# A change to a kernel

A Trainium2 kernel in raw Bass. Each change is traced through the code before it is run; then its result is given, and at the end why.

## The inputs

From the reference program:

~~~python
kernel_name = 'mk_macaron_d1_jaxref_r8_b0f5b7'
~~~

The reference program's inputs, by name, type and shape:

~~~text
L0_attn_x: float32 [16, 256, 128]
L0_attn_W_attn: float32 [128, 384]
L0_attn_b_attn: float32 [384]
L0_attn_W_proj: float32 [128, 128]
L0_attn_b_proj: float32 [128]
L0_ffn_Wg: float32 [16, 128]
L0_ffn_bg: float32 [16]
L0_ffn_Wgu: float32 [16, 128, 256]
L0_ffn_bgu: float32 [16, 256]
L0_ffn_Wd: float32 [16, 128, 128]
L0_ffn_bd: float32 [16, 128]
~~~

## The kernel

This version passes the check below. Parts that the changes do not touch are left out, as marked.

~~~python
from contextlib import ExitStack
import numpy as np
import concourse.bass as bass
from concourse import mybir
F32 = mybir.dt.float32
F32R = mybir.dt.float32r
BF16 = mybir.dt.bfloat16
I32 = mybir.dt.int32
U32 = mybir.dt.uint32
ALU = mybir.AluOpType
ACT = mybir.ActivationFunctionType
AX = mybir.AxisListType
P = 128
B, T, C = 16, 256, 128
N = B * T
NT = N // P
# ... lines 17 to 22 stand in the diff
QSIDE = NQ // SIDES
TSIDE = NT // SIDES
REGION = N // SIDES + P
TILES = TSIDE * TOPK + E
TABW = 2 * TILES
LAST = C - 1
UNROLL = 8
DUOS = UNROLL // 2
TURNS = TILES // UNROLL
PAIRS = TILES // 2
# ... lines 33 to 38 left out
H, D = 16, 8
SCALE = D ** -0.5
GRP = 4
QT = T // P
HALF = P // 2
PARTS = HALF // D
QUARTER = P // 4
MAXP = 2
# ... lines 47 to 52 stand in the diff
K_Z, K_MQ, K_MK = 338, 466, 594
K_SEL = 722
K_EW = K_SEL + GRP * P
K_W = K_EW + E
# ... lines 57 to 77 left out
class Chain:
    def __init__(self, eng, sem):
        self.eng, self.sem, self.count, self.turns = eng, sem, 0, 0
    def mark(self, ins):
        ins.then_inc(self.sem, 1)
        self.count += 1
        return self.count + self.turns
    def wait(self, value=None):
        self.eng.wait_ge(self.sem, self.count + self.turns if value is None else value)
# ... lines 87 to 93 left out
def build_block(nc, x, w_g, g_last, w_gu, up_last, w_d, b_d, attn_last, b_proj, w_attn, w_proj, konst, out):
    ctx = ExitStack()
    with ctx:
# ... lines 97 to 100 left out
        banks = ctx.enter_context(nc.psum_tensor("banks", [P, 8, 512], F32))
        bank = [banks[:, i, :] for i in range(8)]
# ... lines 103 to 107 left out
        kc = sb("konst_sb", [P, K_W])
        ident = kc[:, K_ID:K_ID + P]
        tri = sb("tri", [P, P], BF16)
        ones = sb("ones", [P, P], BF16)
        utri = sb("utri", [E, 2 * E], BF16)
# ... lines 113 to 121 left out
        VW = 6 * 2 * D
# ... lines 123 to 136 left out
        macc = sb("macc", [P, NQ + SIDES, E], BF16)
        msum = sb("msum", [P, NQ, E])
        gap = sb("gap", [P, NT])
# ... lines 140 to 145 left out
        wts = sb("wts", [P, TOPK, NT])
        cnt = sb("cnt", [E, P])
        cntr = sb("cntr", [E, P])
        ntile = sb("ntile", [E, P], BF16)
        cum = sb("cum", [P, 2 * E])
        delta = sb("delta", [P, SIDES, E])
# ... lines 152 to 196 left out
        def merged(f, q):
            return f == 1 and q < MERGED
        def rows_of(f, q):
            at = NT * C + q * QUAD * C if f == 0 else SLOTS * QT * GRP * VW + 3 * GRP * P + q * QUAD * C
            if at + QUAD * C > NT * TOPK * C:
                return last_row
            return by_token[:, at:at + QUAD * C].rearrange("p (n c) -> p n c", c=C)
        def before(q):
# ... lines 205 to 219 stand in the diff
        s_x = [sem(f"s_x{i}") for i in range(NQ)]
        s_bias3 = sem("s_bias3")
        s_setup = sem("s_setup")
# ... lines 223 to 226 left out
        s_rstd = sem("s_rstd")
        s_xn = sem("s_xn")
        s_xnTp = sem("s_xnTp")
        s_xnT = sem("s_xnT")
        s_logit = sem("s_logit")
        s_mask = sem("s_mask")
        s_rank = sem("s_rank")
        s_pos = sem("s_pos")
        s_scat = [sem(f"s_scat{g}") for g in range(SIDES)]
        s_count = sem("s_count")
        s_ntile = sem("s_ntile")
        s_cum = sem("s_cum")
        s_table = sem("s_table")
        s_tab = sem("s_tab")
        s_zero = sem("s_zero")
        s_wts = sem("s_wts")
# ... lines 243 to 259 left out
        s_read = sem("s_read")
# ... lines 261 to 277 left out
        a_s = sem("a_s")
# ... lines 279 to 300 left out
        def stack_pair(sp, turn, half):
            x = turn * 2 + half
            first = isinstance(x, int)
# ... lines 304 to 326 left out
        def _(sp):
# ... lines 328 to 343 left out
            sp.dma_start(rows_dram[0:SIDES * E * REGION, :].rearrange("(r w) c -> w r c", w=REGION)[0:P, :, :],
                         zeros[:, :].unsqueeze(1).to_broadcast([P, SIDES * E, C])).then_inc(s_zero, 16)
# ... lines 346 to 348 left out
            def table_of(p):
                g = p % SIDES
                sp.wait_ge(s_table, p + 1)
                for k in range(2):
                    sp.dma_start(tab[0:1, g, k * TILES:(k + 1) * TILES], tabc[0:TILES, k:k + 1]).then_inc(s_tab, 16)
                sp.wait_ge(s_tab, 32 * (p + 1))
# ... lines 355 to 359 left out
            def load_turn(p, t):
                for k in range(DUOS):
                    if k % 2 == 0:
# ... lines 363 to 368 stand in the diff
            for f in range(2):
                first, second = 2 * f, 2 * f + 1
                if f == 1:
                    stack_rest(sp)
                table_of(first)
                if f == 0:
# ... lines 375 to 382 stand in the diff
                if f == 0:
                    stack_pair(sp, 0, 0)
# ... lines 385 to 389 left out
        def _(pool):
# ... lines 391 to 393 left out
            def stored(p):
                for k in range(DUOS):
                    pool.wait_ge(s_store[k], 16 * TURNS * (p + 1))
                pool.wait_ge(s_tilepos, p + 1)
            def gather(q, to, done, those, paces=None):
                for j in those:
                    if paces is not None:
                        pool.wait_ge(*paces[j])
                    c = q * QUAD * TOPK + j
                    pool.indirect_dma_start(
                        out=to[:, j, :], out_offset=None,
                        in_=results_dram[q // QSIDE], in_offset=bass.IndirectOffsetOnAxis(ap=tilepos[:, c:c + 1], axis=0)).then_inc(done, 16)
# ... lines 406 to 433 left out
            def root(f, group, lo, hi):
                pool.wait_ge(s_veps, f * len(GROUPS) + group + 1)
                ts = slice(lo * QUAD, hi * QUAD)
                nc.gpsimd.tensor_tensor(rstd[:, ts], veps[:, ts], neghalf[:, ts], ALU.pow).then_inc(s_rstd, 1)
            def scatter(f, those, paces=None):
                for j in those:
                    q, c = j // (QUAD * TOPK), j
                    if j % (QUAD * TOPK) == 0:
                        pool.wait_ge(s_pos, f * NQ + q + 1)
                    if paces is not None:
                        pool.wait_ge(*paces[j - those[0]])
                    pool.indirect_dma_start(
                        out=rows_dram, out_offset=bass.IndirectOffsetOnAxis(ap=posi[:, c:c + 1], axis=0),
                        in_=rows_of(f, q)[:, j // TOPK % QUAD, :], in_offset=None).then_inc(s_scat[q // QSIDE], 16)
            def of_quads(lo, hi):
                return range(lo * QUAD * TOPK, hi * QUAD * TOPK)
            for f in range(2):
                if f == 0:
# ... lines 452 to 460 left out
                    every = range(QUAD * TOPK)
# ... lines 462 to 467 left out
                    gather_pair(1, every[4:8], of_second)
                    combine(1)
                    root_of_pair(1)
# ... lines 471 to 516 stand in the diff
                        paces = [(s_y, 3 * PAIRS + 4 + (q * QUAD * TOPK + j) * 2 // 3) for j in range(QUAD * TOPK)] if q < QSIDE else None
                        gather(q, last_results[:, q * QUAD * TOPK:(q + 1) * QUAD * TOPK, :], s_got[q], range(QUAD * TOPK), paces)
        def attention_scalar(act, router):
            def evac_xT(x, at=7):
                act.wait_ge(a_Tp, x + 1)
                nc.scalar.activation(xaT[:, :], bank[at][:, :], ACT.Identity).then_inc(a_xT, 1)
            def take(which, x, at=7):
                act.wait_ge(a_made[which], x + 1)
                beyond_first(act, a_low[which], x)
                nc.scalar.activation(rest[which][:, :], bank[at][:, :], ACT.Identity).then_inc(a_taken[which], 1)
            def high(which, x):
                act.wait_ge(a_taken[which], x + 1)
                beyond_first(act, a_spread[which], x * 48)
                nc.scalar.activation(parts[which][:, 0, :], rest[which][:, :], ACT.Identity).then_inc(a_high[which], 1)
            def evac_v(x, half, at=7):
                act.wait_ge(a_v, x + 1)
                to = vz_pairs[:, half * 4 * QT * GRP:(half + 1) * 4 * QT * GRP, 0:3:2, 0:D]
                nc.scalar.activation(to, bank[at][:, :].rearrange("p (a j d) -> p a j d", j=2, d=D), ACT.Identity).then_inc(a_vs, 1)
            def evac_max(t, s):
# ... lines 536 to 538 left out
                nc.scalar.activation(mT[:, s % 2, :], bank[7][:, 0:QT * P], ACT.Identity, scale=-1.0).then_inc(a_mT, 1)
            def exp(t, s):
                n = t * UNITS + s
                act.wait_ge(a_st, n + 1)
                nc.scalar.activation(pT[:, s % 2, :],
                                     banks[:, 3:6, :].rearrange("p a q -> p (a q)"), ACT.Exp, scale=SCALE).then_inc(a_exp, 1)
# ... lines 545 to 551 left out
            def first_pair(p, t, k):
# ... lines 553 to 597 left out
        def _(act):
            def evac_xn(f, q):
                act.wait_ge(s_xnTp, f * NQ + q + 1)
                if merged(f, q):
# ... lines 602 to 610 stand in the diff
                if f == 0:
# ... lines 612 to 622 stand in the diff
                held = {}
                def copy_weights(p, t, k):
# ... lines 625 to 633 left out
                def evac_x(p, t, k):
                    act.wait_ge(s_xTp, p * PAIRS + (t * DUOS + (k + 1)))
                    nc.scalar.activation(xT[:, k % 2, :], bank[k % 2][:, 0:2 * P], ACT.Identity).then_inc(s_xT, 1)
                def sigmoid(p, t, k):
                    act.wait_ge(s_gu, p * PAIRS + (t * DUOS + (k + 1)))
                    nc.scalar.activation(sig[:, k % 2, :, :].rearrange("p n f -> p (n f)"), bank[2 + k % 2][:, 0:2 * P],
                                         ACT.Sigmoid, scale=ALPHA).then_inc(s_sig, 1)
# ... lines 641 to 647 stand in the diff
            def settle():
                ch.wait()
                ch.mark(nc.vector.memset(spare[:, :], 0.0))
            def stats(x):
                dve.wait_ge(a_comb, x + 1)
                ch.mark(nc.vector.memset(spare3[:, :], 0.0))
                for i in range(QUAD):
                    ch.mark(nc.vector.bn_stats(a_st6[:, i, :], row(x, i)))
            def moments():
# ... lines 657 to 659 left out
                ch.wait()
                nc.vector.tensor_scalar(a_ve[:, :], a_mv[:, :, 1], EPS, None, ALU.add).then_inc(a_veps, 1)
            def normalise(x):
                dve.wait_ge(a_rstd, x + 1)
                beyond_first(dve, a_Tp, x)
                if isinstance(x, int) and x == 0:
                    nc.vector.memset(xa[:, :, LAST:C], 1.0)
                for i in range(QUAD):
                    last = nc.vector.tensor_scalar(xa[:, i, 0:LAST], row(x, i)[:, 0:LAST], a_mv[:, i, 0:1], a_rs[:, i:i + 1], ALU.subtract, ALU.mult)
                last.then_inc(a_xn, 1)
# ... lines 670 to 704 left out
            def first_pair(p, t, k):
# ... lines 706 to 756 left out
        def _(dve):
            ch = Chain(dve, s_vec)
            def setup():
                dve.wait_ge(s_const, 48)
                nc.vector.tensor_copy(tri[:, :], kc[:, K_TRI:K_TRI + P]).then_inc(s_setup, 1)
# ... lines 762 to 767 left out
                nc.vector.tensor_copy(mask_k[:, :], kc[:, K_MK:K_MK + P]).then_inc(s_asetup, 1)
                nc.vector.memset(ysum[:, :], 1.0).then_inc(a_ysum, 1)
                nc.vector.memset(xs[:, 0:QT, :], 0.0).then_inc(s_asetup, 1)
                nc.vector.tensor_copy(select[:, :, :].rearrange("p a k -> p (a k)"), kc[:, K_SEL:K_SEL + GRP * P]).then_inc(s_asetup, 1)
                ch.mark(nc.vector.memset(mparts_wide[:, :, :], 0.0))
            for f in range(2):
                def stats(q):
                    if f == 0:
                        dve.wait_ge(s_x[q], 16)
                    else:
                        dve.wait_ge(a_x2, 2 * q + 3)
                    for t in range(QUAD * q, QUAD * q + QUAD):
                        ch.mark(nc.vector.bn_stats(st6[:, t, :], xr[:, t, :]))
                    ch.wait()
                    for t in range(QUAD * q, QUAD * q + QUAD):
                        ch.mark(nc.vector.bn_aggr(mv[:, t, :], st6[:, t, :]))
                def variances(q0, q1):
# ... lines 785 to 797 stand in the diff
                    last.then_inc(s_xn, 1)
                reads = {}
                def read(q, what, ins):
                    if merged(f, q):
                        ins.then_inc(s_read, 1)
# ... lines 803 to 805 left out
                def after_read(q, what):
                    if merged(f, q):
                        dve.wait_ge(s_read, reads[what, q])
                    else:
                        ch.wait()
                def read_logits(q):
                    dve.wait_ge(s_logit, f * NQ + q + 1)
                    read(q, "logits", nc.vector.tensor_copy(lg[:, q, :, :], logits_bank(f, q).rearrange("p (n e) -> p n e", n=QUAD)))
                def top2(q):
                    ts = slice(QUAD * q, QUAD * q + QUAD)
                    after_read(q, "logits")
                    for i in range(QUAD):
                        ch.mark(nc.vector.max(mx[:, QUAD * q + i, :], lg[:, q, i, :]))
                    ch.wait()
                    for i in range(QUAD):
                        ch.mark(nc.vector.max_index(mi[:, QUAD * q + i, :], mx[:, QUAD * q + i, :], lg[:, q, i, :]))
                    ch.mark(nc.vector.tensor_tensor(gap[:, ts], mx[:, ts, 0], mx[:, ts, 1], ALU.subtract))
                    ch.wait()
                    ch.mark(nc.vector.tensor_copy(mif[:, ts, :], mi[:, ts, 0:TOPK]))
                    ch.wait()
                    ch.mark(nc.vector.tensor_tensor(
                        oh[:, ts, :, :].rearrange("p n k e -> p (n k) e"),
                        kc[:, K_E:K_E + E].unsqueeze(1).to_broadcast([P, QUAD * TOPK, E]),
                        mif[:, ts, :].rearrange("p n k -> p (n k)").unsqueeze(2).to_broadcast([P, QUAD * TOPK, E]), ALU.is_equal))
                    ch.wait()
                    ch.mark(nc.vector.tensor_tensor(mask[:, ts, :], oh[:, ts, 0, :], oh[:, ts, 1, :], ALU.add))
                    ch.wait()
                    ch.mark(nc.vector.tensor_reduce(msum[:, q, :], mask[:, ts, :].rearrange("p n e -> p e n"), AX.X, ALU.add))
                    ch.wait()
                    nc.vector.tensor_tensor(macc[:, before(q) + 1, :], macc[:, before(q), :], msum[:, q, :], ALU.add).then_inc(s_mask, 1)
                def read_ranks(q):
                    dve.wait_ge(s_rank, f * NQ + q + 1)
                    read(q, "ranks", nc.vector.tensor_tensor(rank[:, q, :, :], ranks_bank(f, q).rearrange("p (n e) -> p n e", n=QUAD),
                                                             kc[:, K_BASE + q // QSIDE * E:K_BASE + (q // QSIDE + 1) * E].unsqueeze(1).to_broadcast([P, QUAD, E]), ALU.add))
                def positions(q):
                    after_read(q, "ranks")
                    for k in range(TOPK):
                        ch.mark(nc.vector.tensor_tensor(
                            rsel[:, q, :, :].rearrange("p (n k) e -> p n k e", k=TOPK)[:, :, k, :],
                            oh[:, QUAD * q:QUAD * q + QUAD, k, :], rank[:, q, :, :], ALU.mult))
                    ch.wait()
                    cs = slice(QUAD * TOPK * q, QUAD * TOPK * (q + 1))
                    ch.mark(nc.vector.tensor_reduce(posf[:, cs], rsel[:, q, :, :], AX.X, ALU.add))
                    ch.wait()
                    nc.vector.tensor_copy(posi[:, cs], posf[:, cs]).then_inc(s_pos, 1)
                def split_biases():
                    dve.wait_ge(s_bias3, 16)
                    ch.mark(nc.vector.tensor_copy(bias_hi[:, :], bias_in[:, :]))
                    ch.wait()
                    ch.mark(nc.vector.tensor_tensor(bias_in[:, :], bias_in[:, :], bias_hi[:, :], ALU.subtract))
                    ch.wait()
                    ch.mark(nc.vector.tensor_copy(bias_mid[:, :], bias_in[:, :]))
                    ch.wait()
                    ch.mark(nc.vector.tensor_tensor(bias_in[:, :], bias_in[:, :], bias_mid[:, :], ALU.subtract))
                    ch.wait()
# ... lines 861 to 883 stand in the diff
                    ch.wait()
                    ch.mark(nc.vector.tensor_tensor(hot[:, :], below[:, E:2 * E], below[:, 0:E], ALU.subtract))
                    ch.mark(nc.vector.tensor_scalar(rowof[:, :], delta[:, p % SIDES, :], -1.0, kc[:, K_ROW128:K_ROW128 + 1], ALU.mult, ALU.add))
                    ch.wait()
                    ch.mark(nc.vector.tensor_tensor(tmp2[:, 0, :], hot[:, :], kc[:, K_EW:K_EW + E], ALU.mult))
                    ch.mark(nc.vector.tensor_tensor(tmp2[:, 1, :], hot[:, :], rowof[:, :], ALU.mult))
                    ch.wait()
                    ch.mark(nc.vector.tensor_reduce(tabf[:, :], tmp2[:, :, :], AX.X, ALU.add))
# ... lines 892 to 897 stand in the diff
                    moved = rsel[:, g * QSIDE:(g + 1) * QSIDE, :, :].rearrange("p q a e -> p (q a) e")
                    ch.mark(nc.vector.tensor_tensor(moved, oh[:, g * TSIDE:(g + 1) * TSIDE, :, :].rearrange("p n k e -> p (n k) e"),
                                                    delta[:, g, :].unsqueeze(1).to_broadcast([P, TSIDE * TOPK, E]), ALU.mult))
                    ch.wait()
                    ch.mark(nc.vector.tensor_reduce(ofs[:, :], moved, AX.X, ALU.add))
                    ch.wait()
                    nc.vector.tensor_tensor(tilepos[:, cs], ofs[:, :], posf[:, cs], ALU.add).then_inc(s_tilepos, 1)
# ... lines 905 to 912 left out
                if f == 0:
                    first_pair, units = attention_vector(dve, ch, router, in_tiles)
# ... lines 915 to 923 left out
                    for q in range(NQ):
# ... lines 925 to 938 left out
                        if q == QSIDE - 1:
                            table(0)
# ... lines 941 to 962 stand in the diff
                    gated, ups = (buf[:, k % 2, :, :].rearrange("p n f -> p (n f)") for buf in (sig, upc))
                    ch.mark(nc.vector.scalar_tensor_tensor(out=gated, in0=gu[:, 0:2 * P], scalar=LIMIT, in1=gated, op0=ALU.min, op1=ALU.mult))
                    ch.mark(nc.vector.tensor_scalar(ups, gu[:, 2 * P:4 * P], LIMIT, -LIMIT, ALU.min, ALU.max))
                    ch.wait()
                    nc.vector.scalar_tensor_tensor(out=gT[:, k, :], in0=ups, scalar=1.0, in1=gated, op0=ALU.add, op1=ALU.mult).then_inc(s_gated, 1)
                held = {}
                def evac_y(p, t, k):
# ... lines 970 to 972 left out
                    if key not in held:
                        held[key] = registers(nc, dve, tab[0:1, p % SIDES, bass.ds(t * UNROLL + k // 2 * 4, 4)], (E - 1) * WB)
                    beyond_first(dve, s_store[k], p * TURNS * 16 + t * 16)
                    dve.wait_ge(s_y, p * PAIRS + (t * DUOS + (k + 1)))
                    for i in range(2):
# ... lines 978 to 992 stand in the diff
                        for t in range(q * QUAD, (q + 1) * QUAD):
                            ins = nc.vector.scalar_tensor_tensor(out=xr[:, t, :], in0=last_results[:, t * TOPK + k, :],
                                                                 scalar=wts[:, k, t:t + 1], in1=xr[:, t, :], op0=ALU.mult, op1=ALU.add)
                            if k < TOPK - 1:
                                ch.mark(ins)
                        if k < TOPK - 1:
                            ch.wait()
                    ins.then_inc(s_comb, 1)
        def attention_tensor(pe, router):
# ... lines 1002 to 1006 left out
            def project(which, x, at=7):
                if which == 0:
                    pe.wait_ge(a_xT, x + 1)
                nc.tensor.matmul(bank[at][:, :], w_in[:, which * C:(which + 1) * C], xaT[:, :], start=True, stop=True).then_inc(a_made[which], 1)
# ... lines 1011 to 1097 left out
            def weigh_values(t, s):
# ... lines 1099 to 1104 left out
                for kt in range(QT):
                    for g in range(GRP):
                        slot = slot_of(s, g)
                        at = slot // 2 * 6 * D + slot % 2 * 2 * D
# ... lines 1109 to 1135 left out
            def first_pair(p, t, k):
# ... lines 1137 to 1154 left out
            def bank7_read(t, s):
                steps = Steps(t, s)
                for step, sem_read in ((steps.q, a_taken[0]), (steps.k, a_taken[1]), (steps.v, a_vs), (steps.x, a_xT)):
                    if step is not None:
                        pe.wait_ge(sem_read, step + 1)
                if steps.divide is not None:
                    pe.wait_ge(a_yn, steps.divide + 2)
                if steps.project is not None:
# ... lines 1163 to 1171 stand in the diff
            def unit(t, s):
                t0, s0 = t, s
                t, s = t + s // UNITS, s % UNITS
# ... lines 1175 to 1199 left out
                if steps.project is not None:
                    channels_first(steps.project)
                if s0 > 0:
# ... lines 1203 to 1209 stand in the diff
                scores(0, 0)
                scores(0, 1)
                for k in range(DUOS):
                    pe.wait_ge(s_ysb[k], 2 * TURNS)
# ... lines 1214 to 1224 left out
        def _(pe):
            pe.wait_ge(s_const, 48)
            pe.wait_ge(s_setup, 2)
            for f in range(2):
                def transposes(q):
# ... lines 1230 to 1236 stand in the diff
                def logits(q):
                    pe.wait_ge(s_xnT, f * NQ + q + 1)
                    if q >= 2:
                        pe.wait_ge(s_mask, f * NQ + q - 1)
                    for i in range(QUAD):
                        last = nc.tensor.matmul(logits_bank(f, q)[:, i * E:(i + 1) * E], xnT_of(f, q)[:, i * P:(i + 1) * P], wg[:, :],
                                                start=True, stop=True)
                    last.then_inc(s_logit, 1)
                def ranks(q):
                    pe.wait_ge(s_mask, f * NQ + q + 1)
                    if q >= 2:
                        pe.wait_ge(s_pos, f * NQ + q - 1)
                    o = ranks_bank(f, q)
                    nc.tensor.matmul(o, tri[:, :], mask[:, QUAD * q:QUAD * q + QUAD, :].rearrange("p n e -> p (n e)"), start=True, stop=False)
                    for i in range(QUAD - 1):
                        n = QUAD - 1 - i
                        nc.tensor.matmul(o[:, (i + 1) * E:].rearrange("p (n e) -> p n e", n=n), ones[:, :],
                                         mask[:, QUAD * q + i, :].unsqueeze(1).to_broadcast([P, n, E]), start=False, stop=False)
# ... lines 1255 to 1283 stand in the diff
                    for i in range(2):
                        last = nc.tensor.transpose(bank[k % 2][:, i * P:(i + 1) * P], xt[:, 2 * k + i, :], ident)
                    last.then_inc(s_xTp, 1)
                def gate_up(p, t, k):
                    pe.wait_ge(s_w, p * PAIRS + (t * DUOS + (k + 1)))
                    pe.wait_ge(s_xT, p * PAIRS + (t * DUOS + (k + 1)))
                    beyond_first(pe, s_gated, p * PAIRS + (t * DUOS + (k - 1)))
                    for i in range(2):
                        for which in range(2):
                            for h in range(2):
                                at = which * 2 * P + i * P
# ... lines 1295 to 1298 left out
                def down(p, t, k):
                    pe.wait_ge(s_gated, p * PAIRS + (t * DUOS + (k + 1)))
                    beyond_first(pe, s_ysb[(k + 2) % DUOS], p * TURNS + (t + k // 2))
                    for i in range(2):
                        for h in range(2):
                            last = nc.tensor.matmul(bank[6 + k % 2][h * HALF:(h + 1) * HALF, i * C:(i + 1) * C],
# ... lines 1305 to 1311 stand in the diff
        b = t * SLOTS + v
        last = isinstance(t, int) and t == TURNS_A - 1
        half = v // 2
        self.half = 1 - half
# ... lines 1316 to 1348 left out
def attention_units(unit):
    unit(0, 0)
    for n in range(TURNS_A * UNITS - 1):
# ... lines 1352 to 1358 stand in the diff
def beyond_first(eng, sem, value):
    if not isinstance(value, int) or value > 0:
        eng.wait_ge(sem, value)
def expert_passes(eng, f, *steps, chain=None, hook=None):
    def slot(p, t, k):
        for behind, step in steps:
            pair = k - behind
            turn, k2 = t + pair // DUOS, pair % DUOS
# ... lines 1367 to 1373 left out
        if hook and isinstance(t, int):
            hook(p, t, k)
    def turn(p, t):
        for k in range(DUOS):
# ... lines 1378 to 1383 stand in the diff
            if chain:
                chain[0].begin(t - 2, chain[1] * DUOS)
            turn(p, t)
# ... lines 1387 to 1424 left out
~~~

## The check

Each version is built for the chip and then run in the instruction-level simulator with its race detector on. The run must end, and the outputs must be finite and agree with the reference within bounds. A version can fail by a data race, a semaphore race, a deadlock, NaN or inf, wrong values, a read of memory that it has not written, or a refusal by the build. The simulator fills memory that was never written with NaN and refuses most reads of bytes that still belong to an earlier tile.

## Change 1, to the kernel above

~~~diff
--- before.py
+++ after.py
@@ -17,6 +17,7 @@
 QUAD = 4
 NQ = NT // QUAD
 GROUPS = ((0, 1), (1, 2), (2, 4), (4, 8))
+GROUPS_2 = ((0, 2), (2, 4), (4, 5), (5, 6), (6, 7), (7, 8))
 MERGED = NQ - 2
 E, TOPK, F = 16, 2, 128
 SIDES = 2
@@ -47,6 +48,7 @@
 SLOTS = 4
 UNITS = SLOTS * GRP
 TURNS_A = B // SLOTS
+ROUTED_FROM = TURNS_A * UNITS - 20
 K_ID, K_TRI = 0, 128
 K_E, K_BASE, K_ROW, K_ROW128 = 256, 272, 304, 305
 K_U = 306
@@ -205,15 +207,24 @@
             return q + q // QSIDE
         def xnT_of(f, q):
             return xT.rearrange("p a c -> p (a c)") if merged(f, q) else xnT[:, q % 2, :]
+        def turn_bank(f, q):
+            return bank[7] if merged(f, q) else bank[4 + q % 2] if f == 1 else bank[q % 2]
         def logits_bank(f, q):
-            return bank[7][:, 0:QUAD * E] if merged(f, q) else bank[2 + q % 2][:, 0:QUAD * E]
+            return turn_bank(f, q)[:, 0:QUAD * E] if f == 1 else bank[2 + q % 2][:, 0:QUAD * E]
         def ranks_bank(f, q):
-            return bank[7][:, QUAD * E:2 * QUAD * E] if merged(f, q) else bank[4 + q % 2][:, 0:QUAD * E]
-        def router_at(n, step):
-            q, later = divmod(n - ROUTER_UNIT[step], 2 * GRP)
-            return q if later == 0 and 0 <= q < MERGED else None
+            return turn_bank(f, q)[:, QUAD * E:2 * QUAD * E] if f == 1 else bank[4 + q % 2][:, 0:QUAD * E]
+        def counts_bank(p):
+            return (bank[6], bank[6], bank[7][:, P:], bank[4][:, P:])[p]
+        def cum_bank(p):
+            return bank[7][:, 0:2 * E] if p < SIDES else counts_bank(p)[:, P + E:P + 3 * E]
+        def router_step(n, first):
+            q, odd = divmod(n - ROUTED_FROM - first, 2)
+            return q if not odd and 0 <= q < MERGED else None
+        def first_table(n, step):
+            return n == ROUTED_FROM + (13, 15)[step]
         def reads_until(n):
-            return sum(2 * GRP * q + ROUTER_UNIT[step] <= n for q in range(MERGED) for step in ("logits", "ranks"))
+            return sum(ROUTED_FROM + 2 * q + first <= n for q in range(MERGED) for first in (3, 5)) + \
+                2 * (n >= ROUTED_FROM + 13) + (n >= ROUTED_FROM + 15)
         last_results = by_token.rearrange("p (n c) -> p n c", c=C)
         s_const = sem("s_const")
         s_wexp = sem("s_wexp")
@@ -363,6 +374,10 @@
                         rows = registers(nc, sp, tab[0:1, p % SIDES, bass.ds(t * UNROLL + (TILES + 2 * k), 4)], SIDES * E * REGION)
                     load(p, t, k, rows)
             def experts(p):
+                if p == SIDES:
+                    for t in range(1, TURNS):
+                        load_turn(p, t)
+                    return
                 load_turn(p, 1)
                 with sp.Fori(2, TURNS) as t:
                     load_turn(p, t)
@@ -375,8 +390,11 @@
                     sp.wait_ge(s_zero, 16)
                 sp.wait_ge(s_scat[0], 16 * TOPK * TSIDE * (f + 1))
                 load_turn(first, 0)
-                table_of(second)
+                if f == 0:
+                    table_of(second)
                 experts(first)
+                if f == 1:
+                    table_of(second)
                 sp.wait_ge(s_scat[1], 16 * TOPK * TSIDE * (f + 1))
                 load_turn(second, 0)
                 experts(second)
@@ -471,46 +489,40 @@
                     gather_pair(2, every, [(s_y, 2 * PAIRS)] * len(every))
                     combine(2)
                     parts_of(0, 1)
-                    scattered = [0]
                     for half in range(B // 2):
                         n = 2 * GRP * half
                         x, y = half + 1, half + 3
                         paces = [(a_st, n + u) for u in (1, 3, 4, 5, 6, 7, 8, 8)]
-                        between = [(a_s, n + u) for u in (7, 8, 9, 10)]
                         def move(those):
                             if y < B // 2:
                                 gather_pair(y, those, paces)
-                            elif half >= 5:
-                                scatter(1, range(scattered[0], scattered[0] + len(those)), paces[those[0]:those[0] + len(those)])
-                                scattered[0] += len(those)
-                        def scatter_between(i):
-                            if half >= 3 and between[i][1] <= B // 2 * 2 * GRP:
-                                scatter(1, range(scattered[0], scattered[0] + 1), between[i:i + 1])
-                                scattered[0] += 1
                         move(every[0:1])
                         if x < B // 2:
                             parts_of(1, x)
                         move(every[1:2])
                         if x + 1 < B // 2:
                             root_of_pair(x + 1)
-                        move(every[2:3])
-                        scatter_between(0)
-                        move(every[3:4])
-                        scatter_between(1)
-                        move(every[4:5])
-                        if 0 < half <= MERGED:
-                            root(1, half - 1, half - 1, half)
-                        scatter_between(2)
+                        move(every[2:5])
+                        if half == 5:
+                            root(1, 0, *GROUPS_2[0])
                         move(every[5:6])
                         if x + 1 < B // 2:
                             parts_of(0, x + 1)
-                        scatter_between(3)
+                        if half == 5:
+                            root(1, 1, *GROUPS_2[1])
                         move(every[6:8])
                         if y < B // 2:
                             combine(y)
+                        if half == 6:
+                            root(1, 2, *GROUPS_2[2])
+                            scatter(1, of_quads(0, 2))
+                            root(1, 3, *GROUPS_2[3])
+                            scatter(1, of_quads(2, 5))
+                            root(1, 4, *GROUPS_2[4])
+                            scatter(1, of_quads(5, 6))
                 else:
-                    root(1, MERGED, MERGED, NQ)
-                    scatter(1, range(scattered[0], NQ * QUAD * TOPK))
+                    root(1, 5, *GROUPS_2[5])
+                    scatter(1, of_quads(6, 8))
                     for q in range(NQ):
                         if q % QSIDE == 0:
                             stored(SIDES + q // QSIDE)
@@ -602,9 +614,9 @@
                     act.wait_ge(s_logit, f * NQ + q)
                 elif q >= 2:
                     act.wait_ge(s_logit, f * NQ + q - 1)
-                nc.scalar.activation(xnT_of(f, q), bank[7] if merged(f, q) else bank[q % 2], ACT.Identity).then_inc(s_xnT, 1)
+                nc.scalar.activation(xnT_of(f, q), turn_bank(f, q), ACT.Identity).then_inc(s_xnT, 1)
             def router(t, s):
-                q = router_at(t * UNITS + s, "turn")
+                q = router_step(t * UNITS + s, 2)
                 if q is not None:
                     evac_xn(1, q)
             for f in range(2):
@@ -612,11 +624,21 @@
                     first_pair, units = attention_scalar(act, router)
                 else:
                     units()
-                for q in range(f * MERGED, NQ):
-                    evac_xn(f, q)
-                act.wait_ge(s_mask, (f + 1) * NQ)
-                nc.scalar.activation(wts[:, 0, :], gap[:, :], ACT.Sigmoid).then_inc(s_wts, 1)
-                nc.scalar.activation(wts[:, 1, :], gap[:, :], ACT.Sigmoid, scale=-1.0).then_inc(s_wts, 1)
+                def weigh_tokens():
+                    act.wait_ge(s_mask, (f + 1) * NQ)
+                    nc.scalar.activation(wts[:, 0, :], gap[:, :], ACT.Sigmoid).then_inc(s_wts, 1)
+                    nc.scalar.activation(wts[:, 1, :], gap[:, :], ACT.Sigmoid, scale=-1.0).then_inc(s_wts, 1)
+                def last_groups(p, t, k):
+                    if p == SIDES:
+                        at = t * DUOS + k
+                        if at == 0:
+                            evac_xn(1, MERGED)
+                        if at == 4:
+                            evac_xn(1, MERGED + 1)
+                if f == 0:
+                    for q in range(NQ):
+                        evac_xn(0, q)
+                    weigh_tokens()
                 if f == 0:
                     act.wait_ge(s_wexp, 64)
                     act.wait_ge(s_fixed, 4)
@@ -641,7 +663,9 @@
                 def store(p, t, k):
                     act.wait_ge(s_ysb[k], p * TURNS + (t + 1))
                     act.dma_start(results_t[p % SIDES][:, bass.ds(t * DUOS + k, 1), :, :], ysb[:, k:k + 1, :, :]).then_inc(s_store[k], 16)
-                expert_passes(act, f, (1, evac_x), (2, sigmoid), (0, copy_weights), (5, store), hook=first_pair)
+                expert_passes(act, f, (1, evac_x), (2, sigmoid), (0, copy_weights), (5, store), hook=first_pair if f == 0 else last_groups)
+                if f == 1:
+                    weigh_tokens()
         def attention_vector(dve, ch, router, in_tiles):
             def row(x, i):
                 return xr[:, bass.ds(x * QUAD + i, 1), :].rearrange("p a c -> p (a c)")
@@ -785,13 +809,10 @@
                     ch.wait()
                     ts = slice(QUAD * q0, QUAD * q1)
                     nc.vector.tensor_scalar(veps[:, ts], mv[:, ts, 1], EPS, None, ALU.add).then_inc(s_veps, 1)
-                def spread(q):
-                    stats(q)
-                    variances(q, q + 1)
                 def normalise(q):
                     if f == 1 and q == NQ - 1:
                         nc.vector.memset(last_row[:, :, LAST:C], 1.0)
-                    dve.wait_ge(s_rstd, len(GROUPS) + min(q, MERGED) + 1 if f == 1 else root_of(q) + 1)
+                    dve.wait_ge(s_rstd, len(GROUPS) + group_of(q) + 1 if f == 1 else root_of(q) + 1)
                     for t in range(QUAD * q, QUAD * q + QUAD):
                         last = nc.vector.tensor_scalar(rows_of(f, q)[:, t - QUAD * q, 0:LAST], xr[:, t, 0:LAST], mv[:, t, 0:1], rstd[:, t:t + 1],
                                                        ALU.subtract, ALU.mult)
@@ -861,23 +882,56 @@
                     nc.vector.tensor_copy(bias_lo[:, :], bias_in[:, :]).then_inc(s_setup, 1)
                 def router(t, s, before):
                     n = t * UNITS + s
-                    steps = (("read_logits", read_logits), ("read_ranks", read_ranks), ("stats", spread)) if before else \
-                        (("normalise", normalise), ("top2", top2), ("positions", positions))
-                    for step, do in steps:
-                        if router_at(n, step) is not None:
-                            do(router_at(n, step))
-                def table(p):
+                    even = n if s % GRP == 0 else n - 1 if s % GRP == 3 else -1
+                    if before:
+                        if s % 2 == 1 and router_step(even, 4) is not None:
+                            top2(router_step(even, 4))
+                        for group, first in enumerate((1, 3, 5, 9, 16)):
+                            if n == ROUTED_FROM + first:
+                                for q in range(*GROUPS_2[group]):
+                                    stats(q)
+                                variances(*GROUPS_2[group])
+                        if router_step(n, 2) is not None:
+                            normalise(router_step(n, 2))
+                        if n == ROUTED_FROM + 18:
+                            normalise(MERGED)
+                        return
+                    if s % 2 == 0 and router_step(even, 4) is not None:
+                        top2(router_step(even, 4))
+                    if router_step(n, 5) is not None:
+                        read_ranks(router_step(n, 5))
+                    if router_step(n, 3) is not None:
+                        read_logits(router_step(n, 3))
+                    if router_step(even, 6) is not None:
+                        positions(router_step(even, 6))
+                    if first_table(n, 0):
+                        table_counts(2)
+                    if first_table(n, 1):
+                        table_rest(2)
+                def counted(p, what, ins):
+                    if p == SIDES:
+                        ins.then_inc(s_read, 1)
+                        reads[what, p] = len(reads) + 1
+                    else:
+                        ch.mark(ins)
+                def after_counted(p, what):
+                    if p == SIDES:
+                        dve.wait_ge(s_read, reads[what, p])
+                    else:
+                        ch.wait()
+                def table_counts(p):
                     base = K_BASE + p % SIDES * E
                     dve.wait_ge(s_count, p + 1)
-                    ch.mark(nc.vector.tensor_tensor(delta[:, p % SIDES, :], bank[6][:, P:P + E], kc[:, base:base + E], ALU.add))
-                    ch.mark(nc.vector.tensor_scalar(cnt[:, :], bank[6][0:E, 0:P], 1.0 / P, (P - 1.0) / P - 0.5 + 0.5 / P, ALU.mult, ALU.add))
-                    ch.wait()
+                    counted(p, "tokens", nc.vector.tensor_tensor(delta[:, p % SIDES, :], counts_bank(p)[:, P:P + E], kc[:, base:base + E], ALU.add))
+                    counted(p, "counts", nc.vector.tensor_scalar(cnt[:, :], counts_bank(p)[0:E, 0:P], 1.0 / P, (P - 1.0) / P - 0.5 + 0.5 / P, ALU.mult, ALU.add))
+                    after_counted(p, "counts")
                     ch.mark(nc.vector.tensor_scalar(cntr[:, :], cnt[:, :], ROUND, None, ALU.add))
                     ch.wait()
                     nc.vector.tensor_scalar(ntile[:, :], cntr[:, :], -ROUND, None, ALU.add).then_inc(s_ntile, 1)
+                def table_rest(p):
                     dve.wait_ge(s_cum, p + 1)
-                    ch.mark(nc.vector.tensor_copy(cum[:, :], bank[7][:, 0:2 * E]))
-                    ch.wait()
+                    counted(p, "sums", nc.vector.tensor_copy(cum[:, :], cum_bank(p)))
+                    after_counted(p, "sums")
                     ch.mark(nc.vector.scalar_tensor_tensor(out=delta[:, p % SIDES, :], in0=cum[:, 0:E], scalar=float(P),
                                                            in1=delta[:, p % SIDES, :], op0=ALU.mult, op1=ALU.subtract))
                     ch.mark(nc.vector.tensor_scalar(below[:, :], cum[:, :], kc[:, K_ROW:K_ROW + 1], None, ALU.is_le))
@@ -892,6 +946,9 @@
                     ch.wait()
                     beyond_first(dve, s_tab, 32 * p)
                     nc.vector.tensor_copy(tabc[:, :], tabf[:, :]).then_inc(s_table, 1)
+                def table(p):
+                    table_counts(p)
+                    table_rest(p)
                 def in_tiles(p):
                     g = p % SIDES
                     cs = slice(g * TSIDE * TOPK, (g + 1) * TSIDE * TOPK)
@@ -941,22 +998,14 @@
                     table(1)
                 else:
                     units()
-                    for q in range(MERGED, NQ):
-                        stats(q)
-                    variances(MERGED, NQ)
-                    for q in range(MERGED, NQ):
-                        normalise(q)
-                    for q in range(MERGED, NQ):
-                        read_logits(q)
-                        top2(q)
-                        read_ranks(q)
-                        positions(q)
-                if f == 1:
-                    for p in (2, 3):
-                        table(p)
-                dve.wait_ge(s_wts, 2 * (f + 1))
-                ch.mark(nc.vector.tensor_scalar(wts[:, :, :], wts[:, :, :], 0.5, None, ALU.mult))
-                ch.wait()
+                    stats(NQ - 1)
+                    variances(NQ - 1, NQ)
+                def halve_weights():
+                    dve.wait_ge(s_wts, 2 * (f + 1))
+                    ch.mark(nc.vector.tensor_scalar(wts[:, :, :], wts[:, :, :], 0.5, None, ALU.mult))
+                    ch.wait()
+                if f == 0:
+                    halve_weights()
                 def gate(p, t, k):
                     dve.wait_ge(s_sig, p * PAIRS + (t * DUOS + (k + 1)))
                     gu = bank[2 + k % 2]
@@ -978,15 +1027,36 @@
                         last = nc.vector.tensor_tensor(ysb[:, k, i, :], bank[6 + k % 2][:, i * C:(i + 1) * C],
                                                        w_all[:, bass.ds(held[key][k % 2 * 2 + i] + EW, C)], ALU.add)
                     last.then_inc(s_ysb[k], 1)
-                def later(p, t, k):
-                    if (p, t) == (2, 0):
-                        if k == 0:
-                            in_tiles(2)
-                        if k == 2:
-                            in_tiles(3)
-                expert_passes(dve, f, (2, gate), (4, evac_y), chain=(ch, 2), hook=first_pair if f == 0 else later)
+                def last_groups(p, t, k):
+                    if p != SIDES:
+                        return
+                    at = t * DUOS + k
+                    if at == 1:
+                        read_logits(MERGED)
+                        top2(MERGED)
+                    if at == 2:
+                        normalise(MERGED + 1)
+                    if at == 4:
+                        read_ranks(MERGED)
+                        positions(MERGED)
+                    if at == 6:
+                        read_logits(MERGED + 1)
+                        top2(MERGED + 1)
+                    if at == 8:
+                        read_ranks(MERGED + 1)
+                        positions(MERGED + 1)
+                    if at == 9:
+                        table_counts(3)
+                    if at == 11:
+                        table_rest(3)
+                    if at == 13:
+                        in_tiles(2)
+                    if at == 15:
+                        in_tiles(3)
+                expert_passes(dve, f, (2, gate), (4, evac_y), chain=(ch, 2), hook=first_pair if f == 0 else last_groups)
                 if f == 0:
                     continue
+                halve_weights()
                 for q in range(NQ):
                     dve.wait_ge(s_got[q], 16 * QUAD * TOPK)
                     for k in range(TOPK):
@@ -1163,9 +1233,9 @@
                     pe.wait_ge(a_x2, steps.project + 2)
             def bank7_free(t, s):
                 n = t * UNITS + s
-                if router_at(n, "turn") is not None:
-                    pe.wait_ge(s_xnT, NQ + router_at(n, "turn") + 1)
-                elif router_at(n, "logits") is not None or router_at(n, "ranks") is not None:
+                if router_step(n, 2) is not None:
+                    pe.wait_ge(s_xnT, NQ + router_step(n, 2) + 1)
+                elif router_step(n, 3) is not None or router_step(n, 5) is not None:
                     pe.wait_ge(s_read, reads_until(n))
                 else:
                     bank7_read(t, s)
@@ -1203,7 +1273,7 @@
                     weigh_values(*after(t0, s0 - 1, 0))
                 if steps.project is not None:
                     project_out(steps.project)
-                if any(router_at(n, step) is not None for step in ("turn", "logits", "ranks")):
+                if any(router_step(n, first) is not None for first in (2, 3, 5)):
                     bank7_read(t, s)
                     router(n)
             def units():
@@ -1230,7 +1300,7 @@
                     pe.wait_ge(s_xn, f * NQ + q + 1)
                     if q >= 2:
                         pe.wait_ge(s_xnT, f * NQ + q - 1)
-                    to = bank[7] if merged(f, q) else bank[q % 2]
+                    to = turn_bank(f, q)
                     for i in range(QUAD):
                         last = nc.tensor.transpose(to[:, i * P:(i + 1) * P], rows_of(f, q)[:, i, :], ident)
                     last.then_inc(s_xnTp, 1)
@@ -1255,29 +1325,55 @@
                     nc.tensor.matmul(o.rearrange("p (n e) -> p n e", n=QUAD), ones[:, :],
                                      macc[:, before(q), :].unsqueeze(1).to_broadcast([P, QUAD, E]), start=False, stop=True).then_inc(s_rank, 1)
                 def router(n):
-                    for step, do in (("turn", transposes), ("logits", logits), ("ranks", ranks)):
-                        if router_at(n, step) is not None:
-                            do(router_at(n, step))
+                    for first, do in ((2, transposes), (3, logits), (5, ranks)):
+                        if router_step(n, first) is not None:
+                            do(router_step(n, first))
+                    if first_table(n, 0):
+                        counts(2)
+                    if first_table(n, 1):
+                        sums(2)
                 def counts(p):
-                    nc.tensor.matmul(bank[6][0:E, 0:P], macc[:, before(QSIDE * (p % SIDES + 1) - 1) + 1, :], ones[:, :], start=True, stop=True)
-                    nc.tensor.matmul(bank[6][:, P:P + E], ones[:, :], macc[:, before(QSIDE * (p % SIDES + 1) - 1) + 1, :], start=True, stop=True).then_inc(s_count, 1)
+                    nc.tensor.matmul(counts_bank(p)[0:E, 0:P], macc[:, before(QSIDE * (p % SIDES + 1) - 1) + 1, :], ones[:, :], start=True, stop=True)
+                    nc.tensor.matmul(counts_bank(p)[:, P:P + E], ones[:, :], macc[:, before(QSIDE * (p % SIDES + 1) - 1) + 1, :], start=True, stop=True).then_inc(s_count, 1)
+                def sums(p):
                     pe.wait_ge(s_ntile, p + 1)
-                    nc.tensor.matmul(bank[7][:, 0:2 * E], ntile[:, :], utri[:, :], start=True, stop=True).then_inc(s_cum, 1)
-                    pe.wait_ge(s_table, p + 1)
+                    nc.tensor.matmul(cum_bank(p), ntile[:, :], utri[:, :], start=True, stop=True).then_inc(s_cum, 1)
                 if f == 0:
                     first_pair, units = attention_tensor(pe, router)
                 else:
                     units()
-                for q in range(f * MERGED, NQ + 1):
-                    if q < NQ:
-                        transposes(q)
-                        logits(q)
-                    if q > f * MERGED:
-                        ranks(q - 1)
-                    if f == 0 and q == QSIDE:
-                        counts(0)
-                for p in ((1,), (2, 3))[f]:
+                def table(p):
                     counts(p)
+                    sums(p)
+                    pe.wait_ge(s_table, p + 1)
+                if f == 0:
+                    for q in range(NQ + 1):
+                        if q < NQ:
+                            transposes(q)
+                            logits(q)
+                        if q > 0:
+                            ranks(q - 1)
+                        if q == QSIDE:
+                            table(0)
+                    table(1)
+                def last_groups(p, t, k):
+                    if p != SIDES:
+                        return
+                    at = t * DUOS + k
+                    if at == 0:
+                        transposes(MERGED)
+                        logits(MERGED)
+                    if at == 3:
+                        ranks(MERGED)
+                    if at == 4:
+                        transposes(MERGED + 1)
+                    if at == 5:
+                        logits(MERGED + 1)
+                    if at == 7:
+                        ranks(MERGED + 1)
+                        counts(3)
+                    if at == 10:
+                        sums(3)
                 def turn_x(p, t, k):
                     for i in range(2):
                         pe.wait_ge(s_xt[2 * k + i], p * TURNS * 16 + (t * 16 + 16))
@@ -1305,7 +1401,7 @@
                                                     gT[:, k, i * P + h * HALF:i * P + (h + 1) * HALF],
                                                     w_tile[:, 2 * k + i, 2 * F:EW], start=i == 0, stop=i == 1)
                     last.then_inc(s_y, 1)
-                expert_passes(pe, f, (1, turn_x), (2, gate_up), (4, down), hook=first_pair if f == 0 else None)
+                expert_passes(pe, f, (1, turn_x), (2, gate_up), (4, down), hook=first_pair if f == 0 else last_groups)
 class Steps:
     def __init__(self, t, s):
         v, j = s // GRP, s % GRP
@@ -1352,7 +1448,8 @@
         unit(n // UNITS, n % UNITS + 1)
 def root_of(q):
     return next(group for group, (lo, hi) in enumerate(GROUPS) if lo <= q < hi)
-ROUTER_UNIT = {"stats": 12, "normalise": 13, "turn": 14, "logits": 15, "read_logits": 16, "top2": 16, "ranks": 17, "read_ranks": 18, "positions": 21}
+def group_of(q):
+    return next(group for group, (lo, hi) in enumerate(GROUPS_2) if lo <= q < hi)
 def registers(nc, eng, table, most):
     return nc.values_load_multi_w_load_instructions(table, engines=[eng.engine], min_val=0, max_val=most,
                                                     skip_runtime_bounds_check_because="the table is made on the chip")[1]
@@ -1378,6 +1475,10 @@
             slot(p, t, k)
     for p in range(f * SIDES, (f + 1) * SIDES):
         peeled = 2 if p == 1 else 0
+        if p == SIDES:
+            for t in range(TURNS):
+                turn(p, t)
+            continue
         turn(p, 0)
         turn(p, 1)
         with eng.Fori(2, TURNS - peeled) as t:
~~~

### Trace

1. Hunks in order.
 - Constants: `GROUPS_2` (6 groups) and `ROUTED_FROM` = 64-20 = 44.
 - Helpers: `turn_bank`, `counts_bank`, `cum_bank`, `router_step`, `first_table`, `reads_until`. In pass 1, banks 7, 4 and 5 now hold transposes, logits and ranks; bank 7 also holds counts and sums for p=2, and bank 4 for p=3.
 - SP: p=2 turns unrolled; `table_of(3)` moved after `experts(2)`.
 - - Pool: scatters and roots moved to halves 5 and 6; `root(1, 5, ...)` and quads 6 and 7 stand in the tail.
 - ACT: evacuations of quads 6 and 7 moved into p=2; `weigh_tokens` after the passes.
 - DVE: router reordered, table split in two, `last_groups` hook, `halve_weights` late.
 - PE: router, `counts`/`sums`, `last_groups`. `expert_passes`: p=2 unrolled.

2. Unit numbers. Quad q (0 to 5) has turn at 46+2q, logits at 47+2q and ranks at 49+2q. `top2` belongs to even 48+2q and positions to even 50+2q; an even number that is 2 mod 4 is served at n+1. So top2 runs at 48, 51 (before), 52, 55 (before), 56, 59 (before); positions at 51, 52, 55, 56, 59, 60. Tables are at 57 and 59. An idle `even` of -1 gives -1-44-4 = -49, whose remainder is odd, so no step. Closed.

3. Does PE wait for something DVE does too late? `ranks(1)` at 51 needs `s_mask` 10, from `top2(1)`, in the "before" half of DVE unit 51 on logits read at 49. `ranks(4)` at 57 needs `s_mask` 13 from `top2(4)` at 56 and `s_pos` 11 from `positions(2)` at 55. `ranks(5)` at 59 needs `top2(5)`, in the before half of 59. `logits(5)` needs `s_mask` 12, from 55. The printed waits form no cycle.

4. Do the roots arrive? DVE raises `s_veps` at 45, 47, 49, 53, 60 and after the units: six, as Pool's `f * len(GROUPS) + group + 1` = 5 to 10 expects. `normalise(0)` at 46 needs `s_rstd` 5, from `root(1, 0)` in half 5. Root 3 follows the scatter of quads 0 and 1, which needs `positions(1)` at 52; its user is `normalise(5)` at 56. Root 4 follows quads 2 to 4, positions at 59; its user is at 62. Closed.

5. The read count. In DVE order: logits 0 is 1, then at 49 ranks 0 and logits 1 are 2 and 3, and so on. `reads_until(57)` = 6+5+2 = 13, matching ranks 4 (10), logits 5 (11), tokens (12), counts (13). `reads_until(59)` = 6+6+2+1 = 15, matching ranks 5 and sums. `reads = {}` is a shared closure name, rebound for f=1 before `units()`. The keys are distinct; lines 803-805 are not shown. The arithmetic agrees.

6. Bytes of bank 7. Logits occupy columns 0:64 and ranks 64:128. `counts_bank(2)` starts at 128, so counts use 128:256, tokens 256:272, sums 272:304. No bytes overlap and all fit in 512. A later `start=True` clears only bits, and the rank group is complete before `counts`. Values are safe.

7. Ordering within bank 7 at n=49. PE issues `logits(1)` then `ranks(0)`. DVE calls `read_ranks(router_step(n, 5))` first, waiting on `s_rank`, so both PE writes are complete before DVE touches the bank. Logits are read afterwards. The later PE use waits `s_read` through `bank7_free`. This holds, and holds for 51, 53 and 55.

8. At n=57 does the same argument hold? PE's `router(n)` runs `logits(5)`, then `ranks(4)` (57-44-5 = 8, q=4), whose last matmul raises `s_rank` to 13. Then `if first_table(n, 0): counts(2)` follows. `counts` has no wait: its matmuls write `bank[7][0:16, 128:256]` and `bank[7][:, 256:272]`.

9. DVE at 57 runs `read_ranks(4)`, whose wait is `dve.wait_ge(s_rank, f * NQ + q + 1)` = 13, and reads `bank[7][:, 64:128]`. `s_count` is waited only later, in `table_counts(2)`. So the read is released by the rank matmul while two more PE writes to bank 7 follow. `s_read` 13 cannot order them, because PE waits for it only after the router step. `read_logits(5)` comes next, also before `s_count`.

10. Could some other wait put counts before the read or after it? `bank7_read` runs before `router(n)`, so it holds back all three steps together. In-order PE issue orders the counts after the ranks but not against DVE. The Trainium skill's PSUM page says two engines on the same bank and quadrant collide even at disjoint columns, a TensorE write against a VectorE read included, and asks that PSUM be guarded by bank and quadrant. Both accesses cover quadrant 0, and the second counts matmul covers all four. This is an unordered bank conflict.

11. n=59 repeats it. PE issues `ranks(5)`, then `sums(2)`, whose only wait is `s_ntile` ≥ 3, raised by DVE at unit 57. Its matmul writes `bank[7][:, 272:304]`, while `read_ranks(5)` is released by `s_rank` 14. Again nothing orders the two.

12. Bank 4 in pass p=2. `ranks(6)` at slot 3 waits `s_mask` 15 from `top2(6)`, which follows the logits read. `counts(3)` at slot 7 follows `ranks(7)`, which waits `s_mask` 16 from `top2(7)` at DVE slot 6; that comes after `positions(6)` at slot 4, which waited for `read_ranks(6)`. `sums(3)` waits `s_ntile` 4, after the reads of counts. Every bank 4 access is ordered, unlike those of steps 8 and 11.

13. Deadlock in p=2? PE 0 needs `s_xn` 15 (DVE unit 62) and ACT 0; DVE 1 needs PE 0; PE 3 needs DVE 1. DVE 2 needs `root(1, 5)`, which Pool reaches after quad 5's scatter. PE 4 needs DVE 2, ACT 4 needs PE 4, PE 5 needs ACT 4, DVE 6 needs PE 5, PE 7 needs DVE 6. DVE 8, 9, PE 10 and DVE 11 follow. SP needs `s_scat[0]` and `s_table` 3 for p=2, and `table_of(3)` comes after those loads. No printed cycle.

14. Other moves. `tabc` for p=3 is rewritten after `s_tab` 96. Quad 6's rows end at column 4608+3072+512 = 8192, inside `by_token`; gathers of quads 0 to 3 stop at 4096, and those from quad 4 on wait for the p=3 stores. `weigh_tokens` waits `s_mask` 16 and `halve_weights` waits `s_wts` 4. The register limit and lines 970-972 are not shown, so nothing is concluded from them.

15. Weighing: values, counts and the printed waits close. The fault met first is at n=57, where PE's `counts(2)` writes bank 7 with no order against DVE's `read_ranks(4)`; n=59 has a second of the same kind. The bytes are disjoint, so only a bank-level conflict can be reported, and that leaves some chance of passing. The forecast is a data race by PSUM bank conflict.

Verdict before the run: it fails with a data race (chance of passing: 36 in 100).

### Result

The version failed with a data race.

~~~text
PsumBankConflict: PSUM bank conflict (core 0): DVE READ(banks) and the earlier PE WRITE(banks) both use PSUM bank 7, partitions 0-31, and nothing orders them: the earlier instruction is PE instruction #3397 and engine DVE is only synchronized with PE instructions through #3395.
Prior Instruction I-12802 :  PE Matmult out=[dt.float32@banks_set+3840:[[4096, 128], [1, 16]]] in=[dt.bfloat16@macc_set+64:[[160, 128], [1, 16]], dt.bfloat16@ones_set:[[128, 128], [1, 128]]] start_tensor_calc=True stop_tensor_calc=True tile_size=(128, 128) tile_position=(0, 0)  update:S[s_count]++1
Current Instruction I-7297 : DVE TensorTensor wait:S[s_rank]>=13 out=[dt.float32@rank_set+256:[[512, 128], [1, 64]]] in=[dt.float32@banks_set+3648:[[4096, 128], [1, 64]], dt.float32@konst_sb_set+288:[[1250, 128], [0, 4], [1, 16]]] op=AluOpType.add  update:S[s_read]++1
~~~

## Trying a fix

Steps 8 and 9 found it: the PE write in bank 7 is `counts(2)`, PE #3397; the DVE read is `read_ranks(4)`, released by `s_rank` 13, synchronized only through #3395. DVE must first wait for the last write: `s_count` 3 here, `s_cum` 3 for step 11's twin.

~~~diff
--- before.py
+++ after.py
@@ -899,4 +899,8 @@
                     if s % 2 == 0 and router_step(even, 4) is not None:
                         top2(router_step(even, 4))
+                    if first_table(n, 0):
+                        dve.wait_ge(s_count, SIDES + 1)
+                    if first_table(n, 1):
+                        dve.wait_ge(s_cum, SIDES + 1)
                     if router_step(n, 5) is not None:
                         read_ranks(router_step(n, 5))
~~~

At 57 and 59 DVE's router now reads bank 7 only after PE's last matmul there. No cycle is added: `counts(2)` has no wait, and `sums(2)` needs `s_ntile` 3, which DVE raised at 57. The fourth increments of `s_count` and `s_cum` come after later DVE work. The remaining risk is a second fault hidden behind unit 57, in the scatters or the unrolled p=2 pass, where left-out lines matter; passing is more likely than not. Chance of passing: 66 in 100.

The patched version passed the check.

The patch cures the fault: DVE now reads the ranks at units 57 and 59 only after PE's last matmul in bank 7 there. It gives up the overlap of DVE's bank 7 reads at those units, `read_logits(5)` at 57 included, with `counts(2)` and `sums(2)`. The first run stopped before unit 59, so no run shows that the `s_cum` wait is needed by itself. The patched version was not run on a chip. The printed lines show no further place to mend.

## Why change 1 failed

The deciding rule is to guard PSUM by bank and quadrant, not by address; it comes from the Trainium skill's PSUM page. A semaphore on one matmul covers that matmul and the earlier ones, not those issued behind it.

Before the change these reads were protected in two ways. The two count matmuls wrote `bank[6]`, away from the ranks in bank 7. The sums matmul did write `bank[7][:, 0:2 * E]`, but it waited for `s_ntile`, which DVE raised in `table(2)`, behind every rank read of that pass.

The PSUM page measured a TensorE write against a VectorE read at disjoint columns raising an error and returning wrong data, so a chip would be harmed if the two overlap (not run).

The trace in hindsight. The forecast was right, and steps 8 to 10 decided it; they hold.

Step 11's second fault, at n=59, is in the code, but the first run stopped before it. The patched version lacks it, since DVE waits for `s_cum` before `read_ranks(5)`.

The first result settles step 15's doubt whether disjoint bytes are reported. The patched version's pass clears, for the simulator, the doubts of steps 5, 13 and 14, where the read bookkeeping, SP's loads and the register limit rested partly on left-out lines.

To carry over. When a matmul is added behind the one whose semaphore releases a VectorE or ScalarE access to PSUM, check whether it writes the same PSUM bank and quadrant, even at other columns; that semaphore orders the access only against the matmul that raised it and the earlier ones, so the added matmul needs an order of its own.
